# A change to a kernel

A Trainium2 kernel in raw Bass. Each change is traced through the code before it is run; then its result is given, and at the end why.

## The inputs

The reference program's inputs, by name, type and shape:

~~~text
x: float32 [1250, 768]
src: int32 [41250]
dst: int32 [41250]
edge_type_34: int32 [41250]
L0_gnn_norm_g: float32 [768]
L0_gnn_norm_b: float32 [768]
L0_gnn_W1: float32 [768, 768]
L0_gnn_a_src1: float32 [4, 192]
L0_gnn_a_dst1: float32 [4, 192]
L0_gnn_b1: float32 [768]
L0_gnn_W2: float32 [768, 192]
L0_gnn_a_src2: float32 [2, 96]
L0_gnn_a_dst2: float32 [2, 96]
L0_gnn_b2: float32 [192]
L0_gnn_Wu: float32 [960, 768]
L0_gnn_bu: float32 [768]
L1_gnn_W_rel: float32 [34, 768, 768]
L1_gnn_W_root: float32 [768, 768]
L1_gnn_b_rgcn: float32 [768]
L1_gnn_W_gcn: float32 [768, 768]
L1_gnn_b_gcn: float32 [768]
~~~

## The kernel

This version passes the check below. Parts that the changes do not touch are left out, as marked.

~~~python
from contextlib import ExitStack
import concourse.bass as bass
from concourse import mybir
ALU = mybir.AluOpType
ACT = mybir.ActivationFunctionType
AX = mybir.AxisListType
F32, F32R, F16, BF16, I32 = (mybir.dt.float32, mybir.dt.float32r, mybir.dt.float16,
                             mybir.dt.bfloat16, mybir.dt.int32)
ABSMAX = bass.bass_isa.ReduceOp.absmax
P = 128
def cdiv(a, b):
    return -(-a // b)
def program(nc, x, src, dst, etype, norm_g, norm_b, W1, a_src1, a_dst1, b1, W2, a_src2, a_dst2, b2,
            Wu, bu, W_rel, W_root, b_rgcn, W_gcn, b_gcn, out):
    N, D = x.shape
    E = src.shape[0]
# ... lines 17 to 20 left out
    NT = cdiv(N, P)
    KT = D // P
    LAST = N - (NT - 1) * P
# ... lines 24 to 26 left out
    def rows(n):
        return LAST if n == NT - 1 else P
    EP = max(p for p in range(1, P + 1) if E % p == 0)
    EC = E // EP
    UT = 4
    UE = UT * P
    UNITS = (E + NT * UE) // UE
    ET = UNITS * UT
    CW = N + R
    BANK = 512
    CBANKS = [(a, min(a + BANK, CW)) for a in range(0, CW, BANK)]
    NBANKS = [(a, min(a + BANK, N)) for a in range(0, N, BANK)]
    HALVES = 2
    CH = D // HALVES
    ctx = ExitStack()
    with ctx:
        def sb(name, shape, dt):
            return ctx.enter_context(nc.sbuf_tensor(name, shape, dt))
        def sem(name):
            return ctx.enter_context(nc.semaphore(name))
        bank = [ctx.enter_context(nc.psum_tensor(f"bank{i}", [P, BANK], F32)) for i in range(8)]
        A0 = 0
        B0 = A0 + NT * CW * 4
        H0 = B0 + NT * N * 4
        M0 = H0 + NT * H1 * (C1 + 1) * 4
        V0 = M0 + NT * N * 2
        VSIZE = 22656
        arena = sb("arena", [P, (V0 + VSIZE) // 4], F32)
        def view(at, shape, dt=F32, parts=P):
            n = 1
            for s in shape:
                n *= s
            size = n * (2 if dt in (F16, BF16) else 4)
            assert at % 4 == 0 and size % 4 == 0 and at + size <= V0 + VSIZE, (at, size)
            v = arena[0:parts, at // 4:(at + size) // 4]
            if dt != F32:
                v = v.bitcast(dt)
            if len(shape) == 2:
                v = v.rearrange("p (a b) -> p a b", a=shape[0])
            elif len(shape) == 3:
                v = v.rearrange("p (a b c) -> p a b c", a=shape[0], b=shape[1])
            return v
        ident = sb("ident", [P, P], F32)
        ones = sb("ones", [P, P], F32)
        tri = sb("tri", [P, P], F32)
        iota = sb("iota", [P, N], F16)
# ... lines 73 to 78 left out
        idx_w = sb("idx_w", [P, ET], I32)
        unit_bucket = sb("unit_bucket", [P, UNITS], I32)
        row_a = sb("row_a", [P, D], F32)
        w_now = sb("w_now", [P, UT], F32)
# ... lines 83 to 89 stand in the diff
        zz = sb("zz", [P, NT, H1], F32)
        lmax = sb("lmax", [P, NT, H1], F32)
        rden = sb("rden", [P, NT], F32)
        stats = sb("stats", [P, NT, 12], F32)
        mv = sb("mv", [P, NT, 2], F32)
        sd = sb("sd", [P, NT], F32)
        rstd = sb("rstd", [P, NT], F32)
        deg = sb("deg", [P, NT], F32)
        dsq = sb("dsq", [P, NT], F32)
        dinv = sb("dinv", [P, NT], F32)
# ... lines 100 to 115 left out
        x1_dram = nc.dram_tensor("x1_dram", (N, D), F32, kind="Internal").ap()
# ... lines 117 to 142 left out
        cT = view(B0, [NT, N])
# ... lines 144 to 173 left out
        xT = [view(wkA + (2 + i) * D * 4, [KT, P]) for i in range(2)]
        yt = [view(wkA + (4 + i) * D * 4, [D]) for i in range(2)]
        Wux = view(M0, [KT, D])
        Wuo = view(M0 + KT * D * 4, [H2, D], F32, C2)
        XH = view(H0, [KT, N], F16)
        XL = view(H0 + KT * N * 2, [KT, N], F16)
        WB = KT * CH * 4
        w_raw = [view(A0 + i * WB, [KT, CH]) for i in range(2)]
        w_hi = [view(A0 + 2 * WB + i * WB, [KT, CH], F16) for i in range(2)]
        w_lo = [view(A0 + 2 * WB + i * WB + WB // 2, [KT, CH], F16) for i in range(2)]
        ybuf = [view(A0 + 4 * WB + i * CH * 4, [CH]) for i in range(4)]
        graw = [view(A0 + 4 * WB + (4 + i) * CH * 4, [CH]) for i in range(UT)]
        graw += [view(M0 + NT * D * 4 + i * CH * 4, [CH]) for i in range(UT)]
# ... lines 187 to 196 stand in the diff
        const_ready = sem("const_ready")
        pool_seq, dve_seq = sem("pool_seq"), sem("dve_seq")
        iota_ready = sem("iota_ready")
        std_ready = sem("std_ready")
# ... lines 201 to 217 left out
        row_loaded = sem("row_loaded")
        a2_loaded, w2a_ready = sem("a2_loaded"), sem("w2a_ready")
        class Gat:
# ... lines 221 to 227 left out
            def acc(g, b, r, lo=0, hi=None):
                at = (b % g.per) * (g.C + 1)
                return bank[b // g.per][0:r, at + lo:at + (g.C + 1 if hi is None else hi)]
        gat1 = Gat("gat1", H1, C1, s1, h1a, out1, row_a)
# ... lines 232 to 237 left out
        xT_psum, xT_ready, y_psum, y_var, y_std, x1_ready = (sem(n) for n in (
            "xT_psum", "xT_ready", "y_psum", "y_var", "y_std", "x1_ready"))
        x1T_psum, x1_hi, x1_lo = (sem(n) for n in ("x1T_psum", "x1_hi", "x1_lo"))
        x1_stored = [sem("x1_stored0"), sem("x1_stored1")]
# ... lines 242 to 248 stand in the diff
        w_loaded_now = [sem(f"w_loaded_now{t}") for t in range(UT)]
# ... lines 250 to 257 stand in the diff
        SORT_PARTS = 11
        SORT_STEPS = EC // NL // SORT_PARTS
        H_BANK, HB = 3, 3
        H_EARLY = 7
        H_FIRST = 16
        H_ORDER = ([(n, 0) for n in range(H_EARLY)] + [(n, 1) for n in range(H_EARLY)]
                   + [(n, q) for n in range(H_EARLY, NT) for q in range(HALVES)])
        assert SORT_PARTS * SORT_STEPS * NL == EC
        def h_with(m):
            left = NT * HALVES - H_FIRST
            return range(H_FIRST + left * m // SORT_PARTS, H_FIRST + left * (m + 1) // SORT_PARTS)
        PAIRS = R // 2
        STEPS = HALVES * (R + 1)
# ... lines 271 to 273 left out
        PER = cdiv(UNITS, 2 * (PAIRS - 2))
        AGG_PAIRS = UNITS // (2 * PER)
        SPLIT_AT = [1, 4, 7][:PER]
        UNIT_AT = [3, 6, 9][:PER]
        assert R % 2 == 0 and UNITS == AGG_PAIRS * 2 * PER and UNITS % 2 == 0 and AGG_PAIRS <= PAIRS - 2
# ... lines 279 to 288 stand in the diff
        def wuse(q, i, j):
            return i + (q * PAIRS + 1)
        def yslot(j, n):
            return (j * NT + n) % YB
        def yuse(q, i, j, n):
            return i * (2 * NT // YB) + (q * R * NT // YB + (j * NT + n) // YB)
        def unit(q, i, m, c):
            return i * m + (c + q * UNITS), c % 2, i * (m // 2) + (c // 2 + q * (UNITS // 2))
        class Count:
            def __init__(self, s):
                self.s, self.n = s, 0
            def add(self, ins, k=1):
# ... lines 301 to 305 left out
        def _(sp):
# ... lines 307 to 310 left out
            sp.dma_start(xs[0:LAST, NT - 1, :], x[full:N, :]).then_inc(x_loaded, 16)
            sp.dma_start(W1s[:, :, 0:D], W1.rearrange("(k p) o -> p k o", p=P)).then_inc(w1_loaded, 16)
            sp.dma_start(row_a[:, :], b1.partition_broadcast(P)).then_inc(row_loaded, 16)
            sp.wait_ge(counts_ready, 1)
            sp.dma_start(W2s[:, :, 0:D2], W2.rearrange("(k p) o -> p k o", p=P)).then_inc(w2_loaded, 16)
            for t, v in ((a_src2, a2s), (a_dst2, a2d)):
                sp.dma_start(v, t.rearrange("h c -> (h c)").partition_broadcast(P)).then_inc(a2_loaded, 16)
            sp.dma_start(b2row, b2.partition_broadcast(P)).then_inc(a2_loaded, 16)
# ... lines 319 to 322 left out
            sp.dma_start(row_a[:, :], bu.partition_broadcast(P)).then_inc(row_loaded, 16)
            sp.wait_ge(gat2.max, NT * H2)
            sp.dma_start(Wux, Wu[0:D, :].rearrange("(k p) o -> p k o", p=P)).then_inc(wu_loaded, 16)
            sp.dma_start(Wuo, Wu[D:D + D2, :].rearrange("(k p) o -> p k o", p=C2)).then_inc(wu_loaded, 16)
# ... lines 327 to 337 left out
            for n in range(NT):
                r = rows(n)
                m = n - XB
                if m >= 0:
                    sp.wait_ge(x1_ready, m + 1)
                    sp.dma_start(x1_dram[m * P:(m + 1) * P, :], yt[m % 2][:, :]).then_inc(x1_stored[m % 2], 16)
                sp.dma_start(xt[n % XB][0:r, :], x[n * P:n * P + r, :]).then_inc(xt_loaded[n % XB], 16)
                if n == XB - 1:
                    sp.wait_ge(o2T_ready, H2 * len(NBANKS))
                    for j in range(2):
                        load(0, 0, j)
            for m in range(NT - XB, NT):
                sp.wait_ge(x1_ready, m + 1)
                sp.dma_start(x1_dram[m * P:m * P + rows(m), :], yt[m % 2][0:rows(m), :]).then_inc(x1_stored[m % 2], 16)
# ... lines 352 to 357 stand in the diff
                for n in range(NT):
                    sp.wait_ge(r_copied, step(q, i, j) * NT + (n + 1 + RB))
                    sp.dma_start(y_dram[q][bass.ds((i * 2 + j) * N + n * P, rows(n)), :],
                                 ybuf[yslot(j, n)][0:rows(n), :]).then_inc(y_stored[yslot(j, n)], 16)
            for q in range(HALVES):
                with sp.Fori(0, PAIRS - 1) as i:
# ... lines 364 to 366 left out
                        store(q, i, j)
                for j in range(2):
                    sp.wait_ge(w_lo_ready, step(q, PAIRS - 1, j) + 1)
                    load(q + 1, 0, j)
# ... lines 371 to 377 stand in the diff
                    sp.wait_ge(o_ready, n - 1)
                sp.dma_start(x1t[n % 2][0:r, :], x1_dram[n * P:n * P + r, :]).then_inc(x1_loaded[n % 2], 16)
                if n >= 1:
                    sp.wait_ge(o_ready, n)
                    sp.dma_start(out[(n - 1) * P:n * P, :], ot[(n - 1) % 2][:, :]).then_inc(out_stored[(n - 1) % 2], 16)
            sp.wait_ge(o_ready, NT)
            sp.dma_start(out[(NT - 1) * P:N, :], ot[(NT - 1) % 2][0:LAST, :]).then_inc(out_stored[(NT - 1) % 2], 16)
            for i in range(2):
                sp.wait_ge(out_stored[i], 16 * len(range(i, NT, 2)))
        @block.gpsimd
        def _(pool):
            n = Count(pool_seq)
            nc.gpsimd.iota(iota_i, pattern=[[1, N]], base=0, channel_multiplier=0).then_inc(iota_ready, 1)
            nc.gpsimd.memset(ones[:, :], 1.0).then_inc(const_ready, 1)
# ... lines 392 to 395 left out
            n.add(nc.gpsimd.memset(ident[:, :], 0.0))
            n.add(nc.gpsimd.memset(tri[:, :], 1.0))
            pool.wait_ge(pool_seq, 2)
            nc.gpsimd.affine_select(out=ident[:, :], in_=ident[:, :], compare_op=ALU.not_equal, fill=1.0, base=0,
# ... lines 400 to 402 left out
            pool.wait_ge(xnT_psum, len(NBANKS) * KT)
            nc.gpsimd.memset(h1a[:, :, :, C1:C1 + 1], 1.0).then_inc(h_ones, 1)
            with pool.Fori(0, EC // NL) as i:
                for k in range(NL):
                    c = i * NL + k
                    pool.wait_ge(oh_lane, c + 1)
                    nc.gpsimd.tensor_tensor(oh_l[0:EP, k, 3, :], oh_l[0:EP, k, 0, :],
                                            typ_f[:, bass.ds(c, 1)].broadcast_to([EP, P]), ALU.mult).then_inc(oh_types, 1)
            pool.wait_ge(sorted_ready, 3)
            with pool.Fori(0, UNITS // DU) as i:
                for j in range(DU):
# ... lines 414 to 420 left out
                    nc.gpsimd.tensor_tensor(off, off, off, ALU.mult).then_inc(cnt_square, 1)
            pool.wait_ge(o1T_psum, len(NBANKS) * KT)
# ... lines 423 to 428 left out
            def weigh(u):
                nc.gpsimd.tensor_copy(idx_now[:, 0, :], idx_w[:, bass.ds(u * UT, UT)]).then_inc(idx_copied, 1)
                pool.wait_ge(idx_copied, u + 1)
                pool.nop(nofuse=True)
                for t in range(UT):
                    nc.gpsimd.indirect_dma_start(
                        out=w_now[:, t:t + 1], out_offset=None, in_=w_dram,
                        in_offset=bass.IndirectOffsetOnAxis(ap=idx_now[:, 0, t:t + 1], axis=0)).then_inc(w_loaded_now[t], 16)
                for t in range(UT):
                    pool.wait_ge(w_loaded_now[t], (u + 1) * 16)
                nc.gpsimd.tensor_copy(w_s[:, bass.ds(u * UT, UT)], w_now[:, :]).then_inc(edge_w, 1)
                pool.wait_ge(edge_w, u + 1)
            def gather(q, i, m, c):
                V, place, _ = unit(q, i, m, c)
                pool.wait_ge(e_hi, V * UT + UT)
                nc.gpsimd.tensor_copy(idx_now[:, place, :], idx_y[:, bass.ds((i * m + c) * UT, UT)]).then_inc(idx_copied, 1)
                pool.wait_ge(idx_copied, V + 1 + UNITS)
                for t in range(UT):
                    pool.wait_ge(e_lo, V * UT + t + 1)
                    pool.nop(nofuse=True)
                    nc.gpsimd.indirect_dma_start(
                        out=graw[place * UT + t], out_offset=None, in_=y_dram[q],
                        in_offset=bass.IndirectOffsetOnAxis(ap=idx_now[:, place, t:t + 1], axis=0))\
                        .then_inc(g_loaded[place * UT + t], 16)
            def stored(q):
# ... lines 454 to 461 stand in the diff
                    stored(q - 1)
                else:
                    pool.wait_ge(rel_inv_stored, 16)
                with pool.Fori(0, AGG_PAIRS) as i:
# ... lines 466 to 472 left out
                with pool.Fori(AGG_PAIRS, PAIRS - 1) as i:
                    for j in range(2):
                        largest(q, i + 1, j)
                for j in range(2):
                    largest(q + 1, 0, j)
            stored(HALVES - 1)
            with pool.Fori(0, UNITS // 2) as i:
                gather(HALVES - 1, i, 2, 0)
                gather(HALVES - 1, i, 2, 1)
        @block.scalar
        def _(act):
            col = lambda v: v.rearrange("(k p) -> p k", p=P)
# ... lines 485 to 497 stand in the diff
                    act.wait_ge(xnT_psum, g * KT + k + 1)
                    nc.scalar.activation(xnT[:, k, a:b], bank[(g * KT + k) % 6][:, 0:b - a], ACT.Identity,
                                         bias=bcol[:, k:k + 1], scale=gcol[:, k:k + 1]).then_inc(xnT_ready, 1)
            act.wait_ge(const_ready, 7)
            hh = H1 // HALVES
            def h_copy(i):
# ... lines 504 to 506 left out
                if q == HALVES - 1:
                    nc.scalar.copy(s1[0:r, n, :], bank[H_BANK + i % HB][0:r, CH:CH + 2 * H1]).then_inc(s1_ready, 1)
                nc.scalar.copy(h1a[0:r, n, q * hh:(q + 1) * hh, 0:C1],
                               bank[H_BANK + i % HB][0:r, 0:CH].rearrange("p (h c) -> p h c", h=hh)).then_inc(h_ready, 1)
            for i in range(H_FIRST):
                h_copy(i)
            for m in range(SORT_PARTS):
                with act.Fori(m * SORT_STEPS, (m + 1) * SORT_STEPS) as i:
                    for k in range(NL):
                        c = i * NL + k
                        at = bass.ds(c, 1)
# ... lines 518 to 520 left out
                        nc.scalar.activation(oh_l[0:EP, k, 2, :], oh_l[0:EP, k, 0, :], ACT.Copy,
                                             scale=dloc_f[:, at]).then_inc(oh_fields, 1)
# ... lines 523 to 528 left out
            nc.scalar.copy(src_s[:, :], bank[0][:, 0:ET]).then_inc(sorted_ready, 1)
            nc.scalar.activation(dst_s[:, :], bank[1][:, 0:ET], ACT.Copy, bias=-1.0).then_inc(sorted_ready, 1)
            nc.scalar.copy(typ_s[:, :], bank[2][:, 0:ET]).then_inc(sorted_ready, 1)
            act.wait_ge(units_ready, 1)
            nc.scalar.copy(credit[:, 0:1], ones[:, 0:1]).then_inc(cnt_copied, len(CBANKS))
            def dst_onehot(i, c):
                act.wait_ge(cnt_square, i * DU + (c + 1))
                off = oh_d[:, c % DU * UT:(c % DU + 1) * UT, :]
                nc.scalar.activation(off, off, ACT.Relu, bias=ones[:, 0:1], scale=-1.0).then_inc(cnt_dst, 1)
# ... lines 538 to 553 left out
            for c in range(NT):
                for g, (a, b) in enumerate(NBANKS):
                    i = c * len(NBANKS) + g
                    act.wait_ge(cT_psum, i + 1)
                    nc.scalar.copy(cT[0:rows(c), c, a:b], bank[i % 6][0:rows(c), 0:b - a]).then_inc(cT_ready, 1)
            def gat(g):
# ... lines 560 to 568 left out
                def leaky(i):
# ... lines 570 to 575 left out
                    nc.scalar.activation(ring[i % 4][0:r, :], bc1[0:r, :], ACT.Identity,
                                         bias=mx[0:r, c, h:h + 1]).then_inc(g.lk, 1)
# ... lines 578 to 596 left out
            for g, (a, b) in enumerate(NBANKS):
                for k in range(KT):
                    i = g * KT + k
                    act.wait_ge(o1T_psum, i + 1)
                    nc.scalar.copy(o1T[:, k, a:b], bank[i % 6][:, 0:b - a]).then_inc(o1T_ready, 1)
            for n in range(NT):
                r = rows(n)
                act.wait_ge(h2_psum, n + 1)
                nc.scalar.copy(s2[0:r, n, :], bank[n % 4][0:r, D2:D2 + 2 * H2]).then_inc(s2_ready, 1)
# ... lines 606 to 608 left out
            for j in range(H2):
                for g, (a, b) in enumerate(NBANKS):
                    i = j * len(NBANKS) + g
                    act.wait_ge(o2T_psum, i + 1)
                    nc.scalar.copy(o2T[:, j, a:b], bank[i][0:C2, 0:b - a]).then_inc(o2T_ready, 1)
            def high(q, i, j):
                c = j
                act.wait_ge(w_scaled, step(q, i, j) + 1)
                nc.scalar.activation(w_hi[c], w_raw[c], ACT.Copy, scale=wscale[:, c:c + 1]).then_inc(w_hi_ready, 1)
# ... lines 618 to 626 left out
            def x_copy(n):
                r = rows(n)
                act.wait_ge(xT_psum, n + 1)
                if n >= 2:
                    act.wait_ge(y_psum, n - 1)
# ... lines 632 to 637 left out
            for n in range(NT):
# ... lines 639 to 642 left out
                nc.scalar.activation(sd[0:r, n:n + 1], rstd[0:r, n:n + 1], ACT.Sqrt).then_inc(y_std, 1)
# ... lines 644 to 648 left out
            def edge_high(q, i, m, c):
                V, place, uses = unit(q, i, m, c)
                for t in range(UT):
                    act.wait_ge(g_loaded[place * UT + t], (uses + 1) * 16)
                    act.wait_ge(e_sum, V * UT + t + 1)
                    nc.scalar.activation(agg_hi[:, t, :], graw[place * UT + t], ACT.Copy,
                                         scale=w_s[:, bass.ds((i * m + c) * UT + t, 1)]).then_inc(e_hi, 1)
            def copy_out(q, i, j, n):
                c = j
                r = rows(n)
                act.wait_ge(r_psum, step(q, i, j) * NT + n + 1)
                to = ybuf[yslot(j, n)][0:r, :]
                act.wait_ge(y_stored[yslot(j, n)], (yuse(q, i, j, n) + 1) * 16)
                nc.scalar.activation(to, bank[n % RB][0:r, 0:CH], ACT.Copy, scale=winv[0:r, c:c + 1]).then_inc(r_copied, 1)
# ... lines 663 to 667 left out
            nc.scalar.copy(credit[:, 1:2], ones[:, 0:1]).then_inc(e_hi, 2 * UT)
            nc.scalar.copy(credit[:, 3:4], ones[:, 0:1]).then_inc(r_copied, RB)
            high(0, 0, 1)
            for q in range(HALVES):
                if q:
                    act.wait_ge(edge_w, UNITS)
                    with act.Fori(0, AGG_PAIRS) as i:
# ... lines 675 to 677 left out
                with act.Fori(AGG_PAIRS if q else 0, PAIRS - 1) as i:
                    for j in range(2):
                        one_step(q, i, j, False)
                        high(q, i + 1, j)
                for j in range(2):
                    one_step(q, PAIRS - 1, j, False)
# ... lines 684 to 710 stand in the diff
                nc.scalar.activation(sd[0:r, n:n + 1], rstd[0:r, n:n + 1], ACT.Sqrt).then_inc(o_std, 1)
        @block.vector
        def _(dve):
            seq = Count(dve_seq)
            def after(ins):
                dve.wait_ge(dve_seq, seq.add(ins))
            dve.wait_ge(iota_ready, 1)
            nc.vector.memset(mv[:, :, :], 1.0)
# ... lines 719 to 721 left out
            for n in range(NT):
                r = rows(n)
                nc.vector.bn_stats(stats[0:r, n, 0:6], xs[0:r, n, 0:D // 2])
                after(nc.vector.bn_stats(stats[0:r, n, 6:12], xs[0:r, n, D // 2:D]))
                nc.vector.bn_aggr(mv[0:r, n, :], stats[0:r, n, :]).then_inc(var_ready, 1)
            dve.wait_ge(std_ready, 1)
            after(nc.vector.reciprocal(rstd[:, :], sd[:, :]))
            for n in range(NT):
                r = rows(n)
# ... lines 731 to 737 stand in the diff
                    ins = nc.vector.tensor_reduce(W1s[:, k, D + j * H1:D + (j + 1) * H1],
                                                  prod.rearrange("p (h c) -> p h c", h=H1), AX.X, ALU.add)
                    after(ins)
            nc.vector.memset(prod[:, 0:1], 0.0).then_inc(w1a_ready, 1)
# ... lines 742 to 746 left out
            after(nc.vector.tensor_scalar(dloc_f, tmp_i, 1.0, None, ALU.add))
# ... lines 748 to 779 left out
            with dve.Fori(0, EC // NL) as i:
                for k in range(NL):
                    c = i * NL + k
                    at = bass.ds(c, 1)
# ... lines 784 to 796 left out
            with dve.Fori(0, UNITS // 2) as i:
                for j in range(2):
# ... lines 799 to 804 left out
                    for t in range(UT):
                        at = bass.ds(u * UT + t, 1)
# ... lines 807 to 809 left out
            dve.wait_ge(cnt_copied, (UNITS + 1) * len(CBANKS))
# ... lines 811 to 820 left out
            dve.wait_ge(h_ready, NT * HALVES)
            for b in range(NT):
                nc.vector.tensor_scalar(mask[:, b, :], counts[:, b, 0:N], 0.0, -BIG, ALU.is_equal,
                                        ALU.mult).then_inc(mask_ready, 1)
# ... lines 825 to 830 left out
            def gat(g):
                nd = [0]
                def spread(colv):
# ... lines 834 to 836 left out
                    nc.vector.tensor_tensor(diag, ident[:, :].unsqueeze(1).broadcast_to([P, NT, P]),
                                            colv.unsqueeze(2).broadcast_to([P, NT, P]), ALU.mult).then_inc(g.diag, 1)
# ... lines 839 to 862 left out
                def minus(i):
# ... lines 864 to 868 left out
                    nc.vector.scalar_tensor_tensor(ring[i % 4][0:r, :], bcL[0:r, :], g.s[0:r, c, h:h + 1],
                                                   ring[i % 4][0:r, :], ALU.add, ALU.max).then_inc(g.t, 1)
                def normalise(h):
                    dve.wait_ge(g.pv, NT * (h + 1))
                    for k in range(g.banks):
# ... lines 874 to 881 left out
                        for b in tiles:
                            r = rows(b)
                            at = slice(h * g.C, (h + 1) * g.C)
# ... lines 885 to 891 left out
                for i in range(g.H * NT):
# ... lines 893 to 897 left out
                    dve.wait_ge(cT_ready, NT * len(NBANKS)) if i == 0 else None
                    nc.vector.scalar_tensor_tensor(ring[i % 4][0:r, :], ring[i % 4][0:r, :], 1.0, cT[0:r, c, :],
                                                   ALU.min, ALU.mult).then_inc(g.p, 1)
# ... lines 901 to 908 left out
            dve.wait_ge(row_loaded, 16)
            dve.wait_ge(cT_psum, NT * len(NBANKS))
# ... lines 911 to 923 left out
            def scale(q, i, j):
# ... lines 925 to 940 left out
            def low(q, i, j):
# ... lines 942 to 946 left out
                nc.vector.scalar_tensor_tensor(w_lo[c], w_raw[c], wscale[:, c:c + 1], w_hi[c],
                                               ALU.mult, ALU.subtract).then_inc(w_lo_ready, 1)
            dve.wait_ge(row_loaded, 32)
# ... lines 950 to 959 left out
            def layernorm(y, r, n, sem_var, sem_std, done_):
# ... lines 961 to 964 left out
                nc.vector.tensor_scalar(rstd[0:r, c], mv[0:r, n, 1:2], EPS, None, ALU.add).then_inc(sem_var, 1)
                dve.wait_ge(sem_std, n + 1)
                rsqrt(small[0:r, c], sd[0:r, c], rstd[0:r, c])
                nc.vector.tensor_scalar(y[0:r, :], y[0:r, :], mv[0:r, n, 0:1], small[0:r, c],
                                        ALU.subtract, ALU.mult).then_inc(done_, 1)
            for n in range(NT):
# ... lines 971 to 973 left out
                dve.wait_ge(y_psum, n + 1)
# ... lines 975 to 989 left out
            def edge_low(q, i, m, c):
                V, place, _ = unit(q, i, m, c)
                for t in range(UT):
                    at = bass.ds((i * m + c) * UT + t, 1)
                    dve.wait_ge(e_sum, V * UT + t + 1)
                    nc.vector.tensor_scalar(agg_oh[:, t, :], iota[:, 0:P], dst_s[:, at], None, ALU.is_equal)
                    dve.wait_ge(e_hi, V * UT + (t + 1 + 2 * UT))
                    nc.vector.scalar_tensor_tensor(agg_lo[:, t, :], graw[place * UT + t], w_s[:, at],
                                                   agg_hi[:, t, :].bitcast(F32), ALU.mult, ALU.subtract).then_inc(e_lo, 1)
            def edge_add(q, i, m, c, roots=0):
                V, place, _ = unit(q, i, m, c)
                b = dve.value_load(unit_bucket[0:1, bass.ds(i * m + c, 1)], min_val=0, max_val=NT - 1)
                o = bass.ds(b * D + q * CH, CH)
                dve.wait_ge(e_sum, V * UT + 2 * UT)
                dve.wait_ge(e_added, V + 2)
                dve.wait_ge(root_added, roots + ROOTS)
                nc.vector.tensor_tensor(hs_flat[:, o], hs_flat[:, o], bank[SUMS + place][:, 0:CH], ALU.add).then_inc(e_added, 1)
            nc.vector.memset(credit[:, 4:5], 0.0).then_inc(e_lo, 2 * UT)
            nc.vector.memset(credit[:, 5:6], 0.0).then_inc(e_added, 2)
            nc.vector.memset(credit[:, 6:7], 0.0).then_inc(root_added, ROOTS)
            scale(0, 0, 1)
# ... lines 1011 to 1017 stand in the diff
                                edge_low(q - 1, i, 2 * PER, j * PER + k)
                                edge_add(q - 1, i, 2 * PER, j * PER + k)
                            scale(q, i + 1, j)
                            dve.wait_ge(r_copied, step(q, i, j) * NT + (NT + RB))
                            low(q, i + 1, j)
                with dve.Fori(AGG_PAIRS if q else 0, PAIRS - 1) as i:
                    for j in range(2):
                        scale(q, i + 1, j)
                        dve.wait_ge(r_copied, step(q, i, j) * NT + (NT + RB))
                        low(q, i + 1, j)
                for j in range(2):
                    scale(q + 1, 0, j)
                    dve.wait_ge(r_copied, step(q, PAIRS - 1, j) * NT + (NT + RB))
                    low(q + 1, 0, j)
            def root_add(i, k):
                n, q = i * 2 + k // 2, k % 2
                r = rows(n) if isinstance(i, int) else P
                o = bass.ds(n * D + q * CH, CH)
                dve.wait_ge(root_psum, i * ROOTS + (k + 1))
                dve.wait_ge(e_added, i * PART + ((HALVES - 1) * UNITS + ROOT_AT[k] + 2))
# ... lines 1038 to 1048 stand in the diff
            edge_low(HALVES - 1, 0, PART, 0)
# ... lines 1050 to 1070 stand in the diff
        def _(pe):
            pe.wait_ge(const_ready, 7)
            for g, (a, b) in enumerate(NBANKS):
                pe.wait_ge(xn_ready, cdiv(b, P))
                for k in range(KT):
# ... lines 1076 to 1078 left out
                    for n in range(a // P, cdiv(b, P)):
                        r = rows(n)
                        ins = nc.tensor.transpose(bank[i % 6][:, n * P - a:n * P - a + r], xs[0:r, n, k * P:(k + 1) * P],
                                                  ident[0:r, 0:r])
                    ins.then_inc(xnT_psum, 1)
            pe.wait_ge(xnT_ready, len(NBANKS) * KT)
# ... lines 1085 to 1121 left out
            pe.wait_ge(h_ready, NT * HALVES)
# ... lines 1123 to 1141 left out
            pe.wait_ge(cnt_copied, (UNITS + 1) * len(CBANKS))
# ... lines 1143 to 1152 left out
            pe.wait_ge(cT_ready, NT * len(NBANKS))
            def gat(g, ones_wait, beside=None):
# ... lines 1155 to 1171 left out
                for h in range(g.H):
                    for c in range(NT):
                        pe.wait_ge(g.p, h * NT + c + 1)
                        rc = rows(c)
# ... lines 1176 to 1185 left out
            def degrees(h):
                for n in range(NT * h // H1, NT * (h + 1) // H1):
                    r = rows(n)
                    for c in range(NT):
                        rc = rows(c)
# ... lines 1191 to 1207 left out
            pe.wait_ge(o1T_ready, len(NBANKS) * KT)
# ... lines 1209 to 1230 left out
            pe.wait_ge(o2T_ready, H2 * len(NBANKS))
# ... lines 1232 to 1249 left out
            for n in range(NT):
# ... lines 1251 to 1264 left out
                ins.then_inc(y_psum, 1)
# ... lines 1266 to 1268 left out
            def edge_sum(q, i, m, c):
                V, place, _ = unit(q, i, m, c)
                acc = bank[SUMS + place][:, 0:CH]
                pe.wait_ge(e_added, V + 1)
                for t in range(UT):
                    pe.wait_ge(e_lo, V * UT + (t + 1 + 2 * UT))
                    nc.tensor.matmul(acc, agg_oh[:, t, :], agg_hi[:, t, :], start=(t == 0), stop=False)
                    nc.tensor.matmul(acc, agg_oh[:, t, :], agg_lo[:, t, :], start=False, stop=(t == UT - 1))\
                        .then_inc(e_sum, 1)
            def product(n, c, acc):
                at = slice(n * P, n * P + rows(n)) if isinstance(n, int) else n
# ... lines 1280 to 1285 left out
            def one_step(q, i, j, edges):
                pe.wait_ge(w_lo_ready, step(q, i, j) + 1)
                for n in range(NT):
                    if edges and n in UNIT_AT:
                        edge_sum(q - 1, i, 2 * PER, j * PER + UNIT_AT.index(n))
                    pe.wait_ge(r_copied, step(q, i, j) * NT + (n + 1))
                    product(n, j, bank[n % RB][0:rows(n), 0:CH]).then_inc(r_psum, 1)
# ... lines 1293 to 1303 left out
            def last_part(i):
                for c in range(PART):
                    if c in ROOT_AT:
                        k = ROOT_AT.index(c)
                        pe.wait_ge(root_added, i * ROOTS + (k + 1))
                        n, r = i * 2 + k // 2, P
                        if isinstance(i, int):
                            r, at = rows(n), n
                        else:
                            at = bass.ds(n * P, P)
                        product(at, k % 2, bank[k][0:r, 0:CH]).then_inc(root_psum, 1)
                    edge_sum(HALVES - 1, i, PART, c)
            pe.wait_ge(w_lo_ready, STEPS)
            pe.wait_ge(r_copied, HALVES * R * NT + RB)
# ... lines 1318 to 1358 stand in the diff
_OUTS = [((1250, 768), 'float32')]
def kernel(**inputs):
    import numpy as _np
    import concourse.bacc as _bacc
# ... lines 1363 to 1366 left out
    for name in _INS:
        a = _np.ascontiguousarray(inputs[name])
        arrays[f"in_{name}_dram"] = a
        args.append(nc.dram_tensor(f"in_{name}_dram", a.shape, _mybir.dt.from_np(a.dtype), kind="ExternalInput").ap())
    for i, (shape, dtype) in enumerate(_OUTS):
        dt = _mybir.dt.from_np(_np.dtype(dtype))
        args.append(nc.dram_tensor(f"out_{i}_dram", shape, dt, kind="ExternalOutput").ap())
# ... lines 1374 to 1377 left out
~~~

## The check

Each version is built for the chip and then run in the instruction-level simulator with its race detector on. The run must end, and the outputs must be finite and agree with the reference within bounds. A version can fail by a data race, a semaphore race, a deadlock, NaN or inf, wrong values, a read of memory that it has not written, or a refusal by the build. The simulator fills memory that was never written with NaN and refuses most reads of bytes that still belong to an earlier tile.

## Change 1, to the kernel above

~~~diff
--- before.py
+++ after.py
@@ -83,7 +83,6 @@
         idx_now = sb("idx_now", [P, 2, UT], I32)
         gcol = sb("gcol", [P, KT], F32)
         bcol = sb("bcol", [P, KT], F32)
-        brcol = sb("brcol", [P, KT], F32)
         s1 = sb("s1", [P, NT, 2 * H1], F32)
         s2 = sb("s2", [P, NT, 2 * H2], F32)
         mx = sb("mx", [P, NT, H1], F32)
@@ -187,10 +186,14 @@
         hs = view(M0, [NT, D])
         hs_flat = view(M0, [NT * D])
         Wg = view(A0, [KT, D])
-        hT = [view(A0 + 2 * WB + i * D * 4, [KT, P]) for i in range(2)]
-        x1t = [view(A0 + 2 * WB + (2 + i) * D * 4, [D]) for i in range(2)]
-        ot = [view(A0 + 2 * WB + (4 + i) * D * 4, [D]) for i in range(2)]
-        assert A0 + 4 * WB + 8 * CH * 4 <= B0 and 2 * WB + 6 * D * 4 <= B0 - A0
+        HK = KT // HALVES
+        uT = view(A0 + 2 * WB, [HK, N])
+        share = view(H0, [NT, D])
+        afterV = M0 + NT * D * 4
+        ot = [view(afterV + i * D * 4, [D]) for i in range(2)]
+        x1t = [view(afterV + (2 + i) * D * 4, [D]) for i in range(2)]
+        assert HK * N * 4 <= 2 * WB and NT * D * 4 <= M0 - H0 and afterV + 4 * D * 4 <= V0 + VSIZE
+        assert A0 + 4 * WB + 8 * CH * 4 <= B0 and UT * CH * 4 == 2 * D * 4
         assert M0 + NT * D * 4 + UT * CH * 4 <= V0 + VSIZE and M0 + (KT + 1) * D * 4 + D * 4 <= V0 + VSIZE
         idx_loaded, x_loaded, w1_loaded, w2_loaded, vec_loaded = (sem(n) for n in (
             "idx_loaded", "x_loaded", "w1_loaded", "w2_loaded", "vec_loaded"))
@@ -242,7 +245,7 @@
         w_loaded = [sem("w_loaded0"), sem("w_loaded1")]
         w_max, w_gmax, w_chain, w_scaled, w_hi_ready, w_lo_ready = (sem(n) for n in (
             "w_max", "w_gmax", "w_chain", "w_scaled", "w_hi_ready", "w_lo_ready"))
-        r_psum, r_copied, hs_zero = sem("r_psum"), sem("r_copied"), sem("hs_zero")
+        r_psum, r_copied, hs_set = sem("r_psum"), sem("r_copied"), sem("hs_set")
         root_psum, root_added = sem("root_psum"), sem("root_added")
         y_stored = [sem(f"y_stored{i}") for i in range(4)]
         edge_w = sem("edge_w")
@@ -250,8 +253,8 @@
         idx_copied = sem("idx_copied")
         g_loaded = [sem(f"g_loaded{i}") for i in range(2 * UT)]
         e_hi, e_lo, e_sum, e_added = sem("e_hi"), sem("e_lo"), sem("e_sum"), sem("e_added")
-        wg_loaded, hT_psum, hT_ready, xw_psum, xw_ready = (sem(n) for n in (
-            "wg_loaded", "hT_psum", "hT_ready", "xw_psum", "xw_ready"))
+        wg_loaded, scaled, uT_psum, uT_ready, share_psum, share_ready = (sem(n) for n in (
+            "wg_loaded", "scaled", "uT_psum", "uT_ready", "share_psum", "share_ready"))
         x1_loaded = [sem("x1_loaded0"), sem("x1_loaded1")]
         gcn_psum, o_var, o_std, o_ready = sem("gcn_psum"), sem("o_var"), sem("o_std"), sem("o_ready")
         out_stored = [sem("out_stored0"), sem("out_stored1")]
@@ -279,10 +282,21 @@
         assert NT % RB == 0 and 2 * NT % YB == 0 and R * NT % YB == 0
         W_EARLY = NT - 3
         PARTS = NT // 2
-        PART = UNITS // PARTS
-        ROOT_AT = [2, 6, 11, 15]
-        assert HALVES == 2 and NT % 2 == 0 and UNITS == PARTS * PART and PART % 2 == 0 and ROOT_AT[-1] < PART - 1
+        ROOT_AT = [1, 3, 5, 7]
         ROOTS = len(ROOT_AT)
+        PART = 2 * ROOTS
+        assert HALVES == 2 and NT % 2 == 0
+        SUM_GROUPS = [(g, k) for g in range(len(NBANKS)) for k in range(HK)]
+        UB = 3
+        PIECES = []
+        for j, (g, k) in enumerate(SUM_GROUPS):
+            if NBANKS[g][1] - NBANKS[g][0] == BANK:
+                PIECES += [("sums", j, range(0, NT // 2)), ("sums", j, range(NT // 2, NT))]
+            else:
+                PIECES += [("sums", j, range(0, NT))]
+        PIECES += [("share", n, None) for n in range(NT)]
+        REST = UNITS - PARTS * PART
+        assert REST == 2 * len(PIECES)
         CHAIN = 5
         def step(q, i, j):
             return i * 2 + (q * R + j)
@@ -352,6 +366,8 @@
             for i in range(2):
                 sp.wait_ge(x1_stored[i], 16 * len(range(i, NT, 2)))
             sp.dma_start(row_a[:, :], b_gcn.partition_broadcast(P)).then_inc(row_loaded, 16)
+            for n in range(NT):
+                sp.dma_start(hs[:, n, :], b_rgcn.partition_broadcast(P)).then_inc(hs_set, 16)
             for i in range(YB):
                 sp.dma_start(credit_dram[i:i + 1, :], ones[0:1, 0:16]).then_inc(y_stored[i], 16)
             def store(q, i, j):
@@ -371,7 +387,6 @@
                     store(q, PAIRS - 1, j)
             sp.wait_ge(w_lo_ready, STEPS)
             sp.dma_start(Wg, W_gcn.rearrange("(k p) o -> p k o", p=P)).then_inc(wg_loaded, 16)
-            sp.wait_ge(root_psum, 2 * NT)
             for n in range(NT):
                 r = rows(n)
                 if n >= 2:
@@ -454,8 +469,6 @@
                 for i in range(YB):
                     pool.wait_ge(y_stored[i], 16 * ((q + 1) * R * NT // YB + 1))
             largest(0, 0, 0)
-            pool.wait_ge(y_psum, NT)
-            nc.gpsimd.memset(hs[:, :, :], 0.0).then_inc(hs_zero, 1)
             largest(0, 0, 1)
             for q in range(HALVES):
                 if q:
@@ -485,13 +498,12 @@
             with nc.allow_non_contiguous_dma(reason="short vectors, a few hundred elements"):
                 act.dma_start(gcol[:, :], col(norm_g)).then_inc(vec_loaded, 16)
                 act.dma_start(bcol[:, :], col(norm_b)).then_inc(vec_loaded, 16)
-                act.dma_start(brcol[:, :], col(b_rgcn)).then_inc(vec_loaded, 16)
             act.dma_start(a1s, a_src1.rearrange("h c -> (h c)").partition_broadcast(P)).then_inc(vec_loaded, 16)
             act.dma_start(a1d, a_dst1.rearrange("h c -> (h c)").partition_broadcast(P)).then_inc(vec_loaded, 16)
             act.wait_ge(const_ready, 7)
             act.wait_ge(var_ready, NT)
             nc.scalar.activation(sd[:, :], mv[:, :, 1], ACT.Sqrt, bias=epsc[:, 0:1]).then_inc(std_ready, 1)
-            act.wait_ge(vec_loaded, 80)
+            act.wait_ge(vec_loaded, 64)
             for g in range(len(NBANKS)):
                 a, b = NBANKS[g]
                 for k in range(KT):
@@ -684,27 +696,35 @@
                     high(q + 1, 0, j)
             act.wait_ge(deg_ready, 1)
             nc.scalar.activation(dsq[:, :], deg[:, :], ACT.Sqrt).then_inc(deg_sqrt, 1)
-            with act.Fori(0, UNITS // 2) as i:
+            def sums_out(q, j):
+                g, k = SUM_GROUPS[j]
+                a, b = NBANKS[g]
+                act.wait_ge(uT_psum, q * len(SUM_GROUPS) + j + 1)
+                nc.scalar.copy(uT[:, k, a:b], bank[j % UB][:, 0:b - a]).then_inc(uT_ready, 1)
+            def share_out(n):
+                r = rows(n)
+                act.wait_ge(share_psum, n + 1)
+                for q in range(HALVES):
+                    ins = nc.scalar.activation(share[0:r, n, q * CH:(q + 1) * CH], bank[3 + q][0:r, 0:CH], ACT.Copy,
+                                               scale=dinv[0:r, n:n + 1])
+                ins.then_inc(share_ready, 1)
+            def piece_out(m):
+                kind, j, cs = PIECES[m]
+                if kind == "share":
+                    share_out(j)
+                elif cs[-1] == NT - 1:
+                    sums_out(0, j)
+            with act.Fori(0, PARTS * ROOTS) as i:
                 edge_high(HALVES - 1, i, 2, 0)
                 edge_high(HALVES - 1, i, 2, 1)
-            def xw_out(n):
-                r = rows(n)
-                for q in range(HALVES):
-                    act.wait_ge(xw_psum, HALVES * n + q + 1)
-                    nc.scalar.activation(hs[0:r, n, q * CH:(q + 1) * CH], bank[2 + 2 * (n % 2) + q][0:r, 0:CH], ACT.Copy,
-                                         scale=dinv[0:r, n:n + 1]).then_inc(xw_ready, 1)
-            for n in range(NT):
-                r = rows(n)
-                act.wait_ge(hT_psum, n + 1)
-                if n >= 2:
-                    act.wait_ge(xw_psum, HALVES * (n - 1))
-                for k in range(KT):
-                    ins = nc.scalar.activation(hT[n % 2][:, k, 0:r], bank[k // 4][:, (k % 4) * P:(k % 4) * P + r],
-                                               ACT.Identity, bias=brcol[:, k:k + 1])
-                ins.then_inc(hT_ready, 1)
-                if n:
-                    xw_out(n - 1)
-            xw_out(NT - 1)
+            for m in range(len(PIECES)):
+                edge_high(HALVES - 1, 0, 2, PARTS * PART + 2 * m)
+                edge_high(HALVES - 1, 0, 2, PARTS * PART + 2 * m + 1)
+                if m:
+                    piece_out(m - 1)
+            piece_out(len(PIECES) - 1)
+            for j in range(len(SUM_GROUPS)):
+                sums_out(1, j)
             for n in range(NT):
                 r = rows(n)
                 act.wait_ge(o_var, n + 1)
@@ -731,7 +751,7 @@
                 nc.vector.tensor_scalar(xs[0:r, n, :], xs[0:r, n, :], mv[0:r, n, 0:1], rstd[0:r, n:n + 1],
                                         ALU.subtract, ALU.mult).then_inc(xn_ready, 1)
             dve.wait_ge(w1_loaded, 16)
-            dve.wait_ge(vec_loaded, 80)
+            dve.wait_ge(vec_loaded, 64)
             for k in range(KT):
                 for j, a in enumerate((a1s, a1d)):
                     after(nc.vector.tensor_tensor(prod, W1s[:, k, 0:D], a, ALU.mult))
@@ -1011,7 +1031,7 @@
             low(0, 0, 1)
             for q in range(HALVES):
                 if q:
-                    dve.wait_ge(hs_zero, 1)
+                    dve.wait_ge(hs_set, 16 * NT)
                     with dve.Fori(0, AGG_PAIRS) as i:
                         for j in range(2):
                             for k in range(PER):
@@ -1038,11 +1058,14 @@
                 dve.wait_ge(root_added, i * ROOTS + (k + ROOTS))
                 nc.vector.scalar_tensor_tensor(hs_flat[0:r, o], bank[k][0:r, 0:CH], winv[0:r, q:q + 1], hs_flat[0:r, o],
                                                ALU.mult, ALU.add).then_inc(root_added, 1)
-            def last_part(i, units):
+                if q == 0:
+                    dve.wait_ge(root_added, i * ROOTS + (k + ROOTS + 1))
+                    nc.vector.tensor_scalar(hs_flat[0:r, o], hs_flat[0:r, o], dinv[0:r, bass.ds(n, 1)], None,
+                                            ALU.mult).then_inc(scaled, 1)
+            def last_part(i):
                 q = HALVES - 1
                 for c in range(PART):
-                    if c + 1 < units:
-                        edge_low(q, i, PART, c + 1)
+                    edge_low(q, i, PART, c + 1)
                     edge_add(q, i, PART, c, i * ROOTS + sum(at <= c for at in ROOT_AT))
                     if c + 1 in ROOT_AT:
                         root_add(i, ROOT_AT.index(c + 1))
@@ -1050,21 +1073,37 @@
             dve.wait_ge(deg_sqrt, 1)
             rsqrt(dinv[:, :], dsq[:, :], deg[:, :])
             with dve.Fori(0, PARTS - 1) as i:
-                last_part(i, PART + 1)
-            last_part(PARTS - 1, PART)
+                last_part(i)
+            last_part(PARTS - 1)
+            first, last = PARTS * PART, HALVES - 1
+            with dve.Fori(0, REST // 2 - 1) as i:
+                edge_low(last, i, 2, first + 1)
+                edge_add(last, i, 2, first, 2 * NT)
+                edge_low(last, i, 2, first + 2)
+                edge_add(last, i, 2, first + 1, 2 * NT)
+            edge_low(last, 0, 2, UNITS - 1)
+            edge_add(last, 0, 2, UNITS - 2, 2 * NT)
+            edge_add(last, 0, 2, UNITS - 1, 2 * NT)
+            dve.wait_ge(e_added, HALVES * UNITS + 2)
+            for n in range(NT):
+                r = rows(n)
+                nc.vector.tensor_scalar(hs[0:r, n, CH:D], hs[0:r, n, CH:D], dinv[0:r, n:n + 1], None,
+                                        ALU.mult).then_inc(scaled, 1)
             dve.wait_ge(row_loaded, 48)
             for n in range(NT):
                 r = rows(n)
                 y = ot[n % 2]
                 dve.wait_ge(x1_loaded[n % 2], 16 * (n // 2 + 1))
                 dve.wait_ge(gcn_psum, n + 1)
+                dve.wait_ge(share_ready, n + 1)
                 if n >= 2:
                     dve.wait_ge(out_stored[n % 2], 16 * (n // 2))
                 for q in range(HALVES):
                     o = slice(q * CH, (q + 1) * CH)
-                    ins = nc.vector.scalar_tensor_tensor(y[0:r, o], bank[2 + 2 * (n % 2) + q][0:r, 0:CH],
-                                                         dinv[0:r, n:n + 1], x1t[n % 2][0:r, o], ALU.mult, ALU.add)
+                    ins = nc.vector.scalar_tensor_tensor(y[0:r, o], bank[3 + 2 * (n % 2) + q][0:r, 0:CH],
+                                                         dinv[0:r, n:n + 1], share[0:r, n, o], ALU.mult, ALU.add)
                 after(ins)
+                after(nc.vector.tensor_tensor(y[0:r, :], y[0:r, :], x1t[n % 2][0:r, :], ALU.add))
                 after(nc.vector.tensor_tensor(y[0:r, :], y[0:r, :], row_a[0:r, :], ALU.add))
                 layernorm(y, r, n, o_var, o_std, o_ready)
         @block.tensor
@@ -1318,41 +1357,57 @@
             with pe.Fori(0, PARTS - 1) as i:
                 last_part(i)
             last_part(PARTS - 1)
+            def sums(q, j, cs):
+                g, k = SUM_GROUPS[j]
+                a, b = NBANKS[g]
+                if cs[0] == 0 and q * len(SUM_GROUPS) + j >= UB:
+                    pe.wait_ge(uT_ready, q * len(SUM_GROUPS) + j - UB + 1)
+                for c in cs:
+                    rc = rows(c)
+                    at = q * CH + k * P
+                    if j == 0:
+                        pe.wait_ge(scaled, q * NT + c + 1)
+                    ins = nc.tensor.matmul(bank[j % UB][:, 0:b - a], hs[0:rc, c, at:at + P], cT[0:rc, c, a:b],
+                                           start=(c == 0), stop=(c == NT - 1))
+                if cs[-1] == NT - 1:
+                    ins.then_inc(uT_psum, 1)
+            def times_wg(q, n, first_bank):
+                r = rows(n)
+                for o in range(HALVES):
+                    for k in range(HK):
+                        ins = nc.tensor.matmul(bank[first_bank + o][0:r, 0:CH], uT[:, k, n * P:n * P + r],
+                                               Wg[:, q * HK + k, o * CH:(o + 1) * CH], start=(k == 0), stop=(k == HK - 1))
+                return ins
+            pe.wait_ge(root_added, 2 * NT + ROOTS)
+            for m, (kind, j, cs) in enumerate(PIECES):
+                edge_sum(HALVES - 1, 0, 2, PARTS * PART + 2 * m)
+                edge_sum(HALVES - 1, 0, 2, PARTS * PART + 2 * m + 1)
+                if kind == "sums":
+                    sums(0, j, cs)
+                else:
+                    if j == 0:
+                        pe.wait_ge(wg_loaded, 16)
+                        pe.wait_ge(uT_ready, len(SUM_GROUPS))
+                    else:
+                        pe.wait_ge(share_ready, j)
+                    times_wg(0, j, 3).then_inc(share_psum, 1)
             pe.wait_ge(e_added, HALVES * UNITS + 2)
-            pe.wait_ge(root_added, 2 * NT + ROOTS)
-            pe.wait_ge(wg_loaded, 16)
-            def xw(n):
-                r = rows(n)
-                pe.wait_ge(hT_ready, n + 1)
-                if n >= 2:
-                    pe.wait_ge(xw_ready, HALVES * (n - 1))
-                for q in range(HALVES):
-                    for k in range(KT):
-                        ins = nc.tensor.matmul(bank[2 + 2 * (n % 2) + q][0:r, 0:CH], hT[n % 2][:, k, 0:r],
-                                               Wg[:, k, q * CH:(q + 1) * CH], start=(k == 0), stop=(k == KT - 1))
-                    ins.then_inc(xw_psum, 1)
-            for n in range(NT):
-                r = rows(n)
-                if n:
-                    pe.wait_ge(hT_ready, n)
-                for k in range(KT):
-                    ins = nc.tensor.transpose(bank[k // 4][:, (k % 4) * P:(k % 4) * P + r], hs[0:r, n, k * P:(k + 1) * P],
-                                              ident[0:r, 0:r])
-                ins.then_inc(hT_psum, 1)
-                if n:
-                    xw(n - 1)
-            xw(NT - 1)
-            pe.wait_ge(xw_ready, HALVES * NT)
-            for n in range(NT):
-                r = rows(n)
-                if n >= 2:
-                    pe.wait_ge(o_var, n - 1)
-                for q in range(HALVES):
-                    for c in range(NT):
-                        rc = rows(c)
-                        ins = nc.tensor.matmul(bank[2 + 2 * (n % 2) + q][0:r, 0:CH], cT[0:rc, c, n * P:n * P + r],
-                                               hs[0:rc, c, q * CH:(q + 1) * CH], start=(c == 0), stop=(c == NT - 1))
-                ins.then_inc(gcn_psum, 1)
+            pe.wait_ge(share_ready, NT)
+            ahead = 2
+            done = 0
+            for j in range(len(SUM_GROUPS)):
+                sums(1, j, range(NT))
+                groups = (j + 1 - ahead) // HK
+                while groups > 0 and done < min(groups * BANK // P, NT):
+                    pe.wait_ge(uT_ready, len(SUM_GROUPS) + groups * HK)
+                    if done >= 2:
+                        pe.wait_ge(o_var, done - 1)
+                    times_wg(1, done, 3 + 2 * (done % 2)).then_inc(gcn_psum, 1)
+                    done += 1
+            pe.wait_ge(uT_ready, 2 * len(SUM_GROUPS))
+            for n in range(done, NT):
+                pe.wait_ge(o_var, n - 1)
+                times_wg(1, n, 3 + 2 * (n % 2)).then_inc(gcn_psum, 1)
 _INS = ['x', 'src', 'dst', 'edge_type_34', 'L0_gnn_norm_g', 'L0_gnn_norm_b', 'L0_gnn_W1', 'L0_gnn_a_src1',
         'L0_gnn_a_dst1', 'L0_gnn_b1', 'L0_gnn_W2', 'L0_gnn_a_src2', 'L0_gnn_a_dst2', 'L0_gnn_b2', 'L0_gnn_Wu',
         'L0_gnn_bu', 'L1_gnn_W_rel', 'L1_gnn_W_root', 'L1_gnn_b_rgcn', 'L1_gnn_W_gcn', 'L1_gnn_b_gcn']
~~~

### Trace

**Step 1. The hunks in order.**
- `brcol` goes, with its DMA; `vec_loaded` waits drop from 80 to 64 on two engines.
- `hT` goes. New views: `uT` at A0+2·WB, `share` at H0, `ot` and `x1t` at `afterV`.
- `hs_zero` becomes `hs_set`. Semaphores `scaled`, `uT_psum`, `uT_ready`, `share_psum` and `share_ready` replace the hT/xw ones.
- `PART` becomes 8 and `ROOT_AT` `[1, 3, 5, 7]`. `SUM_GROUPS`, `PIECES` and `REST` are new.
- SP fills `hs` with `b_rgcn` by ten DMAs and drops the `root_psum` wait. Pool drops its memset.
- ACT gains `sums_out`, `share_out` and `piece_out`. DVE scales `hs` by `dinv` and adds `share`. PE runs `sums` and `times_wg` on banks 0 to 6.

**Step 2. Constants.** N=1250 and D=768 give NT=10, LAST=98, KT=6, CH=384, HK=3. `NBANKS` is (0,512), (512,1024), (1024,1250), so `SUM_GROUPS` has 9 entries. Six full-width groups give 12 pieces, three narrow ones 3 and the shares 10: 25 pieces. `assert REST == 2 * len(PIECES)` needs UNITS = 5·8+50 = 90. The old assert wanted UNITS = 5·18 = 90. They agree.

**Step 3. Arena.** WB=9216. `uT` takes 3·1250·4=15000 ≤ 18432. `share` takes 30720, within `M0 - H0` = 30720 plus the ones columns. `afterV` is M0+30720; V0+VSIZE = M0+25000+22656 = M0+47656, and `x1t` ends at M0+43008. `ot` covers 6144 bytes, exactly `graw[4..7]`. Everything fits. What else lives under `x1t` at M0+36864 is in lines left out.

**Step 4. Is `hs` filled too early, over `Wux`?** The old memset waited for `y_psum` ≥ NT. SP now issues its DMAs after both `x1_stored` waits; those stores wait for `x1_ready`, which follows `y_psum` on DVE. That is later than before, over the same bytes. The ten DMAs share `hs_set`, but `dve.wait_ge(hs_set, 16 * NT)` asks for all 160, and the Trainium skill's DMA page warns only against waiting for part of a shared count. Closed. The bias now enters before `W_gcn`, as it did through `brcol`. Four remaining `vec_loaded` DMAs make 64.

**Step 5. Roots with PART=8.** PE issues root k before `edge_sum` of c=1,3,5,7. DVE does `root_add` after `edge_add` of c=0,2,4,6. For k=0, i=0 it waits `e_added` ≥ 0+90+1+2=93: two credits, 90 first-half units and one new unit. Met. Ten `scaled` increments arrive in n order, and the first half's edges are all added by then. The wait `root_added` ≥ k+ROOTS+1 orders the new `tensor_scalar` after the `scalar_tensor_tensor`. Its scalar `dinv[0:r, bass.ds(n, 1)]` is an SBUF [r,1] operand. `dinv` is made before the loop.

**Step 6. The remaining 50 units.** DVE's last part does `edge_low` for unit 40. The loop of 24 trips does lows 41 to 88 and adds 40 to 87; on the last trip, i=23, lows are 87 and 88, adds 86 and 87. The tail does low 89, adds 88 and 89. ACT does 20·2=40 units, then 25·2=50. PE matches. Places are c%2 on all three.

**Step 7. Do the pieces interlock?** PE's m=6 (`sums(0, 3, ...)`) waits `uT_ready` ≥ 1; ACT provides it at m=2 through `piece_out(1)`. PE's m=14 waits for 6; ACT gives the sixth at m=12. PE's m=15 waits `uT_ready` ≥ 9 after units 70 and 71; ACT's m=15 does those highs, then `piece_out(14)`. At m=16 PE waits `share_ready` ≥ 1; ACT's m=16 supplies it after the highs of 72 and 73. No cycle here. `SUMS` and `RB` are in lines left out, so whether banks 3 and 4 avoid the sum banks is not readable from the print.

**Step 8. Does `share` or `uT` overwrite live operands?** Both are written after PE signals from instructions behind every root product on PE's queue. The Trainium skill's TensorE page says matmuls start and complete in program order, so the reads of `XH`, `XL`, `w_hi` and `w_lo` are past. The second `uT` fill waits for `uT_psum` ≥ 10, behind all of `times_wg(0, ...)`. Closed.

**Step 9. PE's final loop.** With `ahead = 2`, `groups = (j + 1 - ahead) // HK`. j=0: -1//3=-1. j=1,2,3: 0. j=4: 3//3=1, and the limit is min(1·512//128, 10)=4, so `done` runs 0 to 3 before j=5.
- PE has issued `sums(1, 0..4)`, so `uT_psum` reaches 9+5=14. Their `uT_ready` waits, up to 9+4-3+1=11, are met by ACT.
- `pe.wait_ge(uT_ready, 9 + 3)`: ACT's `sums_out(1, 2)` meets it.
- done=0 and 1 need no `o_var`; `gcn_psum` becomes 2.
- done=2 waits `o_var` ≥ 1.
- done=3 waits `o_var` ≥ 2.

**Step 10. Can `o_var` reach 2 here?** DVE at n=0 passes `gcn_psum` ≥ 1 and `share_ready` ≥ 1, and `layernorm` increments `o_var` to 1. Its next line is `dve.wait_ge(sem_std, n + 1)`, that is `o_std` ≥ 1. Only after it can DVE start n=1 and make the second increment. `o_std` comes from ACT's final loop, `act.wait_ge(o_var, n + 1)` and then the Sqrt, which stands behind `for j in range(len(SUM_GROUPS)): sums_out(1, j)`. ACT's sequence is in order. It finishes j=4 (`uT_psum` ≥ 14) and then stops at j=5, where `act.wait_ge(uT_psum, q * len(SUM_GROUPS) + j + 1)` is 15. The fifteenth increment is `sums(1, 5, ...)`, which PE issues only after done=3.

So PE waits for `o_var` 2, DVE for `o_std` 1, ACT for `uT_psum` 15, and the last needs PE. The cycle does not depend on timing. The old code had no such ring: ACT finished all `xw_out` work before any `gcn_psum` was needed.

**Step 11. Other places.** SP loads `x1t[0]` and `x1t[1]` without an `o_ready` wait, so DVE is not held there. No printed line credits `o_std`, and a credit would let DVE read `sd` before it is written. The final order of additions equals the old formula.

**Step 12. Weighing.** Layout, counts and arithmetic hold as far as printed. The unseen banks and bytes leave possible races only. The ring at PE's done=3 is met on every schedule, so the forecast is that the run stops there with no output tile finished.

Verdict before the run: it deadlocks (chance of passing: 4 in 100).

### Result

The version deadlocked.

~~~text
DeadlockException: Deadlock detected!
simulate(): machine quiescent with 58 timeline(s) still parked — deadlock:
  core 0 I-10519: parked on SemWait { wait: SyncWait { sync_type: semaphore, id: 235, ant_name: Some("o_std"), wait_mode: sem_ge_imm, wait_value: Some(1), wait_reg: None }, receive_overhead_ns: 7 }
  core 0 I-17201: parked on SemWait { wait: SyncWait { sync_type: semaphore, id: 234, ant_name: Some("o_var"), wait_mode: sem_ge_imm, wait_value: Some(2), wait_reg: None }, receive_overhead_ns: 29 }
[cut]
~~~

## Trying a fix

Steps 9 and 10 found this: DVE is parked on `o_std` ≥ 1 and PE, at done=3, on `o_var` ≥ 2; ACT's wait is cut. Tiles issued inside the `sums` loop must need no `o_std`. Three meet that; capping them at PE leaves ACT's order alone.

~~~diff
--- before.py
+++ after.py
@@ -1399,5 +1399,5 @@
                 sums(1, j, range(NT))
                 groups = (j + 1 - ahead) // HK
-                while groups > 0 and done < min(groups * BANK // P, NT):
+                while groups > 0 and done < min(groups * BANK // P, 3):
                     pe.wait_ge(uT_ready, len(SUM_GROUPS) + groups * HK)
                     if done >= 2:
~~~

Inside the loop the largest wait is now `o_var` ≥ 1, which DVE gives before any `o_std`. PE then issues all nine sums, ACT reaches its Sqrt loop, and tiles 3 to 9 follow with unchanged bank waits. The tile count stays ten. What remains is whatever the deadlock hid: the bytes under `x1t` and the value of `SUMS` are not printed, so a race there is the main risk. Chance of passing: 85 in 100.

The patched version passed the check.

The run confirms that the cap ends the ring and that no second fault hid behind it in the simulator (the patched version was not run on a chip). The patch cures the fault but gives up overlap that the loop was written for and that ACT's order did not allow: tiles 3 to 7 now follow all nine sums. "must need no `o_std`" holds only while ACT's order stays, and only up to j=7: at j=8 `sums(1, 8, ...)` is already issued, so a tile there could wait for `o_std` without a ring. "the largest wait" is true of `o_var` alone; `uT_ready` ≥ 12 also stands in the loop, and `sums(1, 8, ...)` waits there for `uT_ready` ≥ 15.

## Why change 1 failed

The code decides the case: an engine's stream does not pass a wait that is unmet, so an increment behind that wait cannot come. Before the change PE waited for `xw_ready` ≥ HALVES·NT, ahead of the first `gcn_psum`; ACT then had nothing but its Sqrt loop left. The Trainium skill's hang page lists unsatisfiable semaphore waits as a cause of hangs, so a chip would hang too (not run).

The trace in hindsight. The forecast of a deadlock was right, and steps 9 and 10 decided it.

Two statements are false. Step 2 says that the old assert wanted UNITS = 90; `PART` was `UNITS // PARTS` there, so the assert asked only for UNITS = 5·`PART` with an even `PART` of at least 18. Step 11 says "The final order of additions equals the old formula". The first DVE operation now adds `share`, `x1t` follows in a separate add, and `Wg` now multiplies after the `cT` product instead of before it; the algebra is the same, the order is not.

Step 3 (what lies under `x1t`) and step 7 (`SUMS`, `RB`) left doubts on left-out lines. The deadlock did not settle them. The patched version leaves those views and banks as they were, and it passed in the simulator with the race detector on.

To carry over. When an engine's loop is moved to interleave two kinds of work, walk every engine that answers it in stream order. Check that each wait's increment does not stand behind work that the waiting engine issues only later.
